# A change to a kernel

A Trainium2 kernel in Tile for eight cores. Each change is traced through the code before it is run; then its result is given, and at the end why.

## The inputs

From the reference program:

~~~python
kernel_name = 'mk_flamingo_gated_d1_seqx_r8_7691e2'
~~~

The reference program's inputs, by name, type and shape, before any split over the cores:

~~~text
x: bfloat16 [8, 56, 128]
ctx_1024: bfloat16 [8, 1500, 128]
g_xattn: bfloat16 [1]
g_ffn: bfloat16 [1]
L0_xattn_w_q: bfloat16 [128, 128]
L0_xattn_w_k: bfloat16 [128, 128]
L0_xattn_w_v: bfloat16 [128, 128]
L0_xattn_w_o: bfloat16 [128, 128]
L0_ffn_gate_w: bfloat16 [8, 128]
L0_ffn_gate_up_w: bfloat16 [8, 1024, 128]
L0_ffn_down_w: bfloat16 [8, 128, 512]
~~~

## The kernel

This version passes the check below.

~~~python
import math
from concourse import bass, mybir
BF = mybir.dt.bfloat16
F32 = mybir.dt.float32
ACTF = mybir.ActivationFunctionType
ALU = mybir.AluOpType
ENG = mybir.EngineType
T, S, D, H, HD = 56, 1500, 128, 16, 8
E, F = 8, 512
TP = 64
KS = 128
KT = 12
ROWS = [min(KS, S - k * KS) for k in range(KT)]
EPS = 1e-5
BANK = 2048
EPS2 = (0.03564453125, math.sqrt(EPS * D - 0.03564453125 ** 2))
QUARTERS = ((0, 4), (4, 8), (8, 12), (12, 16))
FIRST = ((0, 4), (4, 8), (8, 16))
LO, HI = 1e-20, 1e20
def input_shard_spec():
    sh = ("core_a", "core_b", "hbm")
    return {"x": (sh, None, None), "ctx_1024": (sh, None, None)}
def kernel(tc, ins, outs):
    nc = tc.nc
    x_in, ctx_in = ins["x"], ins["ctx_1024"]
    out = outs[0]
    pe, ve, ac, gp = nc.tensor, nc.vector, nc.scalar, nc.gpsimd
    with (
        tc.sbuf_pool(name="sb", bufs=1) as sb,
        tc.psum_pool(name="ps", bufs=1) as ps,
    ):
        def bank(name, b, n=1, dt=F32):
            per = 512 if dt == F32 else 1024
            shape = [128, per] if n == 1 else [128, n, per]
            return ps.tile(shape, dt, name=name, offset=b * BANK)
        def sbt(shape, dt, name):
            return sb.tile(shape, dt, name=name)
        with tc.manual_schedule(engines={ENG.PE, ENG.Activation, ENG.DVE, ENG.Pool, ENG.SP}):
            ac.preload_act_table_set("natural_log_exp_and_others")
            x_t = sbt([T, D], BF, "x_t")
            nc.sync.dma_start(out=x_t[:], in_=x_in[0])
            wq_t = sbt([128, 128], BF, "wq_t")
            ac.dma_start(out=wq_t[:], in_=ins["L0_xattn_w_q"][:, :])
            onesb = sbt([128, 128], BF, "onesb")
            ve.memset(onesb[:], 1.0)
            idb = sbt([128, 128], BF, "idb")
            gp.affine_select(out=idb[:], in_=onesb[:], pattern=[[-1, 128]], compare_op=ALU.is_equal, fill=0.0, base=0, channel_multiplier=1)
            wk_t = sbt([128, 128], BF, "wk_t")
            gp.dma_start(out=wk_t[:], in_=ins["L0_xattn_w_k"][:, :])
            ctxT = sbt([128, 1536], BF, "ctxT")
            nc.sync.dma_start_transpose(out=ctxT[:, 0:512], in_=ctx_in[0, 0:512, :])
            wv_t = sbt([128, 128], BF, "wv_t")
            nc.sync.dma_start(out=wv_t[:], in_=ins["L0_xattn_w_v"][:, :])
            nc.sync.dma_start_transpose(out=ctxT[:, 512:1488], in_=ctx_in[0, 512:1488, :])
            ctxT2 = sbt([128, 16], BF, "ctxT2")
            nc.sync.dma_start_transpose(out=ctxT2[:, :], in_=ctx_in[0, 1484:1500, :])
            wrm = sbt([128, 128], BF, "wrm")
            ve.memset(wrm[:], 0.5)
            ones16 = sbt([128, H], BF, "ones16")
            ve.memset(ones16[:], 1.0)
            epsb = sbt([128, 1], F32, "epsb")
            ve.memset(epsb[:], EPS)
            xT = sbt([128, 128], BF, "xT")
            ve.memset(xT[:], 0.0)
            rsb = sbt([128, 1], BF, "rsb")
            ve.memset(rsb[:], 0.0)
            cen = sbt([128, 130], BF, "cen")
            ve.memset(cen[:, 128:130], 0.0)
            ms = sbt([128, H], BF, "ms")
            gp.affine_select(out=ms[:], in_=ones16[:], pattern=[[-8, H]], compare_op=ALU.is_ge, fill=0.0, base=0, channel_multiplier=1)
            gp.affine_select(out=ms[:], in_=ms[:], pattern=[[8, H]], compare_op=ALU.is_ge, fill=0.0, base=7, channel_multiplier=-1)
            ve.tensor_scalar(out=cen[:, 0:128], in0=idb[:], scalar1=-1.0 / D, scalar2=None, op0=ALU.add)
            m16 = sbt([128, H, T], BF, "m16")
            for r in range(2):
                ac.copy(m16[:, 8 * r:8 * r + 8, :], ms[:, 8 * r:8 * r + 8].unsqueeze(2).broadcast_to([128, 8, T]))
            g_t = sbt([128, 2], BF, "g_t")
            gp.dma_start(out=g_t[:, 0:1], in_=ins["g_xattn"][:].partition_broadcast(128))
            gp.dma_start(out=g_t[:, 1:2], in_=ins["g_ffn"][:].partition_broadcast(128))
            wo_t = sbt([128, 128], BF, "wo_t")
            nc.sync.dma_start(out=wo_t[:], in_=ins["L0_xattn_w_o"][:, :])
            gw_t = sbt([E, 128], BF, "gw_t")
            nc.sync.dma_start(out=gw_t[:], in_=ins["L0_ffn_gate_w"][:, :])
            vv = sbt([128, KT, 8, 17], BF, "vv")
            gp.memset(vv[:, :, :, 16:17], 1.0)
            pbuf = [sbt([128, H, TP], BF, f"pbuf{i}") for i in range(8)]
            for i in range(8):
                gp.memset(pbuf[i][:, :, T:TP], 1.0)
            ec = sbt([128, 2], F32, "ec")
            gp.memset(ec[:], math.e ** 2)
            eg = sbt([128, 2], F32, "eg")
            onT = sbt([128, 192], BF, "onT")
            gp.memset(onT[:, 128:192], 0.0)
            yTs = sbt([128, 128], BF, "yTs")
            gp.memset(yTs[:], 0.0)
            rtb = sbt([128, 1], BF, "rtb")
            gp.memset(rtb[:], 0.0)
            mhalf = sbt([128, 1], F32, "mhalf")
            gp.memset(mhalf[:], -0.5)
            epc = sbt([128, 2], BF, "epc")
            gp.memset(epc[:], 0.0)
            for i in range(2):
                gp.memset(epc[0:1, i:i + 1], EPS2[i])
            hb = [sbt([128, 448], BF, f"hb{i}") for i in range(3)] + [sbt([128, 296], BF, f"hb3{r}") for r in range(2)]
            for h in hb[3:]:
                gp.memset(h[:, 224:296], 0.0)
            ccb = sbt([128, E], BF, "ccb")
            gp.memset(ccb[:], 0.0)
            guT = sbt([128, E * 2 * F], BF, "guT")
            gu_flat = ins["L0_ffn_gate_up_w"][:, :, :].rearrange("e f h -> (e f) h")
            for i in range(4):
                nc.sync.dma_start_transpose(out=guT[:, i * 2048:(i + 1) * 2048], in_=gu_flat[i * 2048:(i + 1) * 2048, :])
            dnT = sbt([128, 4, E * 128], BF, "dnT")
            dn_flat = ins["L0_ffn_down_w"][:, :, :].rearrange("e h f -> (e h) f")
            for a, b in ((0, 512), (512, 768), (768, 1024)):
                nc.sync.dma_start_transpose(out=dnT[:, :, a:b], in_=dn_flat[a:b, :])
            def warm(name, b, n, cols=512, w=None):
                w = bank(name, b) if w is None else w
                for _ in range(n):
                    pe.matmul(w[:, 0:cols].rearrange("p (a b) -> p a b", b=64), lhsT=wrm[:, :],
                              rhs=wrm[:, 0:64].unsqueeze(1).broadcast_to([128, cols // 64, 64]), start=True, stop=True)
            def mm(o, l, r, start=True, stop=True, **kw):
                pe.matmul(o, lhsT=l, rhs=r, start=start, stop=stop, **kw)
            wt = bank("wt", 7)
            warm("", 7, 3, w=wt)
            warm("", 7, 2, 128, w=wt)
            t_x = bank("t_x", 3, dt=BF)
            pe.transpose(t_x[:, 0:T], x_t[:], idb[0:T, 0:T])
            warm("", 7, 3, 128, w=wt)
            warm("", 7, 1, 64, w=wt)
            st = sbt([T, 6], F32, "st")
            mv = sbt([T, 2], F32, "mv")
            lnv = sbt([T, 1], F32, "lnv")
            ve.bn_stats(out=st[:], in_=x_t[:])
            ve.bn_aggr(out=mv[:], in_=st[:])
            ve.tensor_copy(xT[:, 0:T].rearrange("p (a b) -> p a b", a=2), t_x[:, 0:T].rearrange("p (b a) -> p a b", a=2))
            ac.activation(lnv[:], mv[:, 1:2], ACTF.Ln, bias=epsb[0:T, :])
            ac.activation(rsb[0:T, :], lnv[:], ACTF.Exp, scale=-0.5)
            xc_ps = bank("xc_ps", 2)
            mm(xc_ps[:, 0:T], cen[:, 0:128], xT[:, 0:T])
            t_wq = bank("t_wq", 0, dt=BF)
            pe.transpose(t_wq[:, 0:128], wq_t[:], idb[:])
            t_wk = bank("t_wk", 1, dt=BF)
            pe.transpose(t_wk[:, 0:128], wk_t[:], idb[:])
            warm("", 7, 1, 128, w=wt)
            xcT = sbt([128, T], BF, "xcT")
            ve.tensor_copy(xcT[:], xc_ps[:, 0:T])
            wqT = sbt([128, 128], BF, "wqT")
            ve.tensor_copy(wqT[:], t_wq[:, 0:128])
            wkT = sbt([128, 128], BF, "wkT")
            ac.copy(wkT[:], t_wk[:, 0:128])
            rb0 = bank("rb0", 6)
            mm(rb0[:, 0:T], rsb[:, 0:1].broadcast_to([128, 128]), idb[:, 0:T])
            meet = sbt([1, 1], BF, "meet")
            rbs = sbt([128, T], F32, "rbs")
            ve.tensor_scalar_mul(out=rbs[:], in0=rb0[:, 0:T], scalar1=1.0 / math.sqrt(HD))
            q_ps = bank("q_ps", 2)
            mm(q_ps[:, 0:T], wqT[:], xcT[:])
            warm("", 7, 2, 128, w=wt)
            kT = sbt([128, 1536], BF, "kT")
            def kproj(c, b):
                n = min(512, S - c * 512)
                kp = bank(f"kp{c}", b)
                mm(kp[:, 0:n], wkT[:], ctxT[:, c * 512:c * 512 + n])
                return kp, n
            kp0a = bank("kp0a", 5)
            mm(kp0a[:, 0:128], wkT[:], ctxT[:, 0:128])
            ac.copy(kT[:, 0:128], kp0a[:, 0:128])
            kp0b = bank("kp0b", 4)
            mm(kp0b[:, 0:384], wkT[:], ctxT[:, 128:512])
            ac.copy(kT[:, 128:512], kp0b[:, 0:384])
            t_wv = bank("t_wv", 7, dt=BF)
            pe.transpose(t_wv[:, 0:128], wv_t[:], idb[:])
            wvT = sbt([128, 128], BF, "wvT")
            warm("w2", 6, 2, 128)
            qs = sbt([128, T], BF, "qs")
            ve.tensor_copy(meet[:], q_ps[0:1, 0:1])
            ve.tensor_tensor(out=qs[:].rearrange("p (a b) -> p a b", a=2), in0=q_ps[:, 0:T].rearrange("p (a b) -> p a b", a=2),
                             in1=rbs[:].rearrange("p (b a) -> p a b", a=2), op=ALU.mult)
            qbd = sbt([128, H, T], BF, "qbd")
            for a, b in QUARTERS:
                ve.tensor_tensor(out=qbd[:, a:b, :], in0=qs[:].unsqueeze(1).broadcast_to([128, b - a, T]),
                                 in1=m16[:, a:b, :], op=ALU.mult)
            ve.tensor_copy(wvT[:], t_wv[:, 0:128])
            qb = qbd[:].rearrange("p a b -> p (a b)")
            def scores(k):
                b = 2 * (k % 3)
                n = ROWS[k]
                if k == 0:
                    s = []
                    for i, (a, h) in enumerate(FIRST):
                        s.append(bank(f"s0_{i}", (0, 5, 1)[i]))
                        for u in range(a, h, 4):
                            mm(s[i][:, (u - a) * T:(u - a + 4) * T], kT[:, 0:KS], qb[:, u * T:(u + 4) * T])
                    return s
                s = bank(f"s{k}", b, 2)
                for r in range(2):
                    mm(s[0:n, r, 0:448], kT[:, k * KS:k * KS + n], qb[:, 448 * r:448 * (r + 1)])
                return s
            def expo(k, s):
                n = ROWS[k]
                p = pbuf[k % 8]
                if k == 0:
                    for i, (a, h) in enumerate(FIRST):
                        ac.activation(p[:, a:h, 0:T], s[i][:, 0:(h - a) * T].rearrange("p (a b) -> p a b", b=T), ACTF.Exp)
                elif k == KT - 1:
                    for r in range(2):
                        ac.activation(p[0:n, 8 * r:8 * r + 8, 0:T], s[0:n, r, 0:448].rearrange("p (a b) -> p a b", b=T), ACTF.Exp)
                else:
                    ac.activation(p[0:n].rearrange("p (r a) b -> p r a b", r=2)[:, :, :, 0:T],
                                  s[0:n, :, 0:448].rearrange("p r (a b) -> p r a b", a=8), ACTF.Exp)
            def vproj(c, b):
                vp = bank(f"vp{c}", b)
                for i in range(4):
                    k = 4 * c + i
                    mm(vp[0:ROWS[k], i * 128:(i + 1) * 128], ctxT[:, k * KS:k * KS + ROWS[k]], wvT[:])
                return vp
            def vevac(c, vp):
                def cp(r, a, b_):
                    ve.tensor_copy(vv[0:r, 4 * c + a:4 * c + b_, :, 0:16], vp[0:r, a * 128:b_ * 128].rearrange("p (k c d) -> p k c d", k=b_ - a, d=16))
                if c < 2:
                    cp(128, 0, 4)
                else:
                    cp(128, 0, 3)
                    cp(ROWS[11], 3, 4)
            def attnv(k, acc):
                n = ROWS[k]
                p = pbuf[k % 8]
                for c in range(8):
                    mm(acc[:, c * 17:(c + 1) * 17], p[0:n, 2 * c:2 * c + 2, :].rearrange("p a b -> p (a b)"), vv[0:n, k, c, :],
                       start=(k == 0 and c == 0), stop=(k == KT - 1), skip_group_check=True)
            tg = sbt([128, 2], F32, "tg")
            tgh = sbt([128, 1], F32, "tgh")
            hm = sbt([128, 2], F32, "hm")
            wos = sbt([128, 1], F32, "wos")
            woN = sbt([128, 2, 128], BF, "woN")
            woC = sbt([128, 2, 130], BF, "woC")
            gp.memset(woC[:, :, 128:130], 0.0)
            hmt = sbt([128, 2], F32, "hmt")
            gms = sbt([E, 1], F32, "gms")
            gwf = sbt([E, 128], F32, "gwf")
            gwh = sbt([E, 2, 128], BF, "gwh")
            gwc = sbt([128, 2, E], BF, "gwc")
            wr = sbt([128, 2, E], BF, "wr")
            def ins_gw():
                ve.reduce_sum(out=gms[:], in_=gw_t[:], axis=mybir.AxisListType.X)
                ve.tensor_scalar_mul(out=gms[:], in0=gms[:], scalar1=1.0 / D)
                ve.tensor_scalar_sub(out=gwf[:], in0=gw_t[:], scalar1=gms[:])
                ve.tensor_copy(gwh[:, 0, :], gwf[:])
                ve.tensor_tensor(out=gwh[:, 1, :], in0=gwf[:], in1=gwh[:, 0, :], op=ALU.subtract)
            def ins_wo():
                t_wo = bank("t_wo", 7, dt=BF)
                pe.transpose(t_wo[:, 0:128], wo_t[:], idb[:])
                for i in range(2):
                    pe.transpose(t_wo[:, 128 + E * i:128 + E * i + E], gwh[:, i, :], idb[0:E, 0:E])
                ve.tensor_copy(gwc[:], t_wo[:, 128:128 + 2 * E].rearrange("p (a b) -> p a b", a=2))
                ve.reduce_sum(out=wos[:], in_=t_wo[:, 0:128], axis=mybir.AxisListType.X)
                ve.tensor_scalar_mul(out=wos[:], in0=wos[:], scalar1=1.0 / D)
                for hh in range(2):
                    ve.tensor_scalar_mul(out=woN[:, hh, :], in0=t_wo[:, 0:128], scalar1=hmt[:, hh:hh + 1])
                    ve.tensor_scalar(out=woC[:, hh, 0:128], in0=t_wo[:, 0:128], scalar1=wos[:], scalar2=hmt[:, hh:hh + 1], op0=ALU.subtract, op1=ALU.mult)
            def ins_wr():
                wr_ps = bank("wr_ps", 7)
                for i in range(2):
                    mm(wr_ps[:, 0:E], wo_t[:], gwc[:, i, :], start=(i == 0), stop=(i == 1))
                for hh in range(2):
                    ve.tensor_scalar_mul(out=wr[:, hh, :], in0=wr_ps[:, 0:E], scalar1=hmt[:, hh:hh + 1])
            def ins_g():
                ve.tensor_scalar_add(out=tg[:], in0=eg[:], scalar1=1.0)
                ve.reciprocal(tg[:], tg[:])
                ve.tensor_scalar(out=tg[:], in0=tg[:], scalar1=-2.0, scalar2=1.0, op0=ALU.mult, op1=ALU.add)
                ve.tensor_scalar_mul(out=tgh[:], in0=tg[:, 1:2], scalar1=0.5)
                ve.reduce_sum(out=hm[:], in_=ms[:].rearrange("p (c h) -> p h c", h=2), axis=mybir.AxisListType.X)
                ve.tensor_scalar_mul(out=hmt[:], in0=hm[:], scalar1=tg[:, 0:1])
            oc = bank("oc", 0)
            onat = bank("onat", 1)
            def ins_res(oc, onat, lg):
                mm(oc[:, 0:T], cen[:, 0:128], xT[:, 0:T], start=True, stop=False)
                mm(onat[:, 0:128], xT[:], idb[:], start=True, stop=False)
                for i in range(2):
                    mm(lg[:, 0:E], xT[:], gwc[:, i, :], start=(i == 0), stop=False)
            def x1n_start(x1n):
                mm(x1n[:, 0:130], xT[:], cen[:], start=True, stop=False)
                mm(x1n[:, 128:130], onesb[:], epc[:], start=False, stop=False)
            gp.tensor_tensor(out=eg[:], in0=ec[:], in1=g_t[:], op=ALU.pow)
            st_ = {}
            def sc(k):
                st_[k] = scores(k)
                expo(k, st_[k])
            sc(0)
            sc(1)
            kp1, _ = kproj(1, 6)
            ve.tensor_copy(ctxT[:, 1488:1500], ctxT2[:, 4:16])
            ve.tensor_copy(kT[:, 512:1024], kp1[:, :])
            sc(2)
            kp2, n2 = kproj(2, 7)
            ve.tensor_copy(kT[:, 1024:1500], kp2[:, 0:n2])
            sc(3)
            vevac(0, vproj(0, 6))
            sc(4)
            vevac(1, vproj(1, 7))
            sc(5)
            vevac(2, vproj(2, 6))
            ins_gw()
            ins_g()
            sc(6)
            acc = bank("acc", 6)
            attnv(0, acc)
            attnv(1, acc)
            sc(7)
            attnv(2, acc)
            attnv(3, acc)
            sc(8)
            attnv(4, acc)
            ins_wo()
            sc(9)
            attnv(5, acc)
            attnv(6, acc)
            sc(10)
            attnv(7, acc)
            ins_wr()
            lg = bank("lg", 7)
            sc(11)
            attnv(8, acc)
            ins_res(oc, onat, lg)
            attnv(9, acc)
            attnv(10, acc)
            x1n = bank("x1n", 3)
            x1n_start(x1n)
            warm("w5", 2, 1, 256)
            attnv(11, acc)
            warm("w6", 2, 4, 256)
            gl = [sbt([128, 448], BF, f"gl{i}") for i in range(4)]
            yo = sbt([T, D], BF, "yo")
            flag = sbt([1, 1], mybir.dt.int32, "flag")
            def tail(p, fast, acc, oc, onat, lg, x1n):
                ac.preload_act_table_set("gelu_and_others")
                accv = acc[:, 0:136].rearrange("p (c d) -> p c d", c=8)
                ri = sbt([128, 8], F32, p + "ri")
                ve.reciprocal(ri[:], accv[:, :, 16])
                on = sbt([128, 8, 16], BF, p + "on")
                ve.tensor_tensor(out=on[:], in0=accv[:, :, 0:16], in1=ri[:].unsqueeze(2).broadcast_to([128, 8, 16]), op=ALU.mult)
                t_on = bank(p + "t_on", 4, dt=BF)
                pe.transpose(t_on[:, 0:128], on[:].rearrange("p a b -> p (a b)"), idb[:])
                if fast:
                    warm("w7", 2, 2, 256)
                ve.tensor_copy(onT[:, 0:128], t_on[:, 0:128])
                for hh in range(2):
                    mm(x1n[:, 0:130], onT[:, hh * TP:hh * TP + 128], woC[:, hh, :], start=False, stop=(hh == 1))
                sq = sbt([T, D + 2], BF, p + "sq")
                vs = sbt([T, 1], F32, p + "vs")
                ac.activation(sq[:], x1n[0:T, 0:130], ACTF.Square, scale=1.0 / math.sqrt(D), accum_out=vs[:])
                for hh in range(2):
                    mm(lg[:, 0:E], onT[:, hh * TP:hh * TP + 128], wr[:, hh, :], start=False, stop=(hh == 1))
                for hh in range(2):
                    mm(oc[:, 0:T], woC[:, hh, 0:128], onT[:, hh * TP:hh * TP + T], start=False, stop=(hh == 1))
                for hh in range(2):
                    mm(onat[:, 0:128], onT[:, hh * TP:hh * TP + 128], woN[:, hh, :], start=False, stop=False)
                if fast:
                    f1 = sbt([128, 8], F32, "f1")
                    ve.tensor_scalar(out=f1[:], in0=ri[:], scalar1=1.0 / HI, scalar2=None, op0=ALU.is_ge)
                    f2 = sbt([128, 8], F32, "f2")
                    ve.scalar_tensor_tensor(out=f2[:], in0=ri[:], scalar=1.0 / LO, in1=f1[:], op0=ALU.is_le, op1=ALU.mult)
                    fs = sbt([128, 1], BF, "fs")
                    with nc.allow_low_precision(reason="a count of at most 8 is exact in bf16"):
                        ve.reduce_sum(out=fs[:], in_=f2[:], axis=mybir.AxisListType.X)
                gp.tensor_tensor(out=rtb[0:T, :], in0=vs[:], in1=mhalf[0:T, :], op=ALU.pow)
                dlr = sbt([T, 1], F32, p + "dlr")
                mx = sbt([T, 8], F32, p + "mx")
                ve.max(out=mx[:], in_=lg[0:T, 0:E])
                dl = sbt([T, 1], F32, p + "dl")
                ve.tensor_scalar(out=dl[:], in0=mx[:, 0:1], scalar1=mx[:, 1:2], scalar2=0.5, op0=ALU.subtract, op1=ALU.mult)
                th = sbt([T, 1], F32, p + "th")
                gp.tensor_tensor(out=dlr[:], in0=dl[:], in1=rtb[0:T, :], op=ALU.mult)
                ac.activation(th[:], dlr[:], ACTF.Tanh)
                x1c = sbt([128, T], F32, p + "x1c")
                ve.tensor_copy(x1c[:], oc[:, 0:T])
                s1 = sbt([T, E], F32, p + "s1")
                ve.tensor_scalar(out=s1[:], in0=lg[0:T, 0:E], scalar1=mx[:, 0:1], scalar2=tgh[0:T, :], op0=ALU.is_ge, op1=ALU.mult)
                s12 = sbt([T, E], F32, p + "s12")
                ve.tensor_scalar(out=s12[:], in0=lg[0:T, 0:E], scalar1=mx[:, 1:2], scalar2=tgh[0:T, :], op0=ALU.is_ge, op1=ALU.mult)
                p2 = sbt([T, E], F32, p + "p2")
                ve.scalar_tensor_tensor(out=p2[:], in0=s1[:], scalar=2.0, in1=s12[:], op0=ALU.mult, op1=ALU.subtract)
                if fast:
                    fl = bank("fl", 4)
                    mm(fl[:, 0:1], onesb[:], fs[:])
                    warm("w8", 2, 4, 256)
                rb = bank(p + "rb", 5)
                mm(rb[:, 0:T], rtb[:, 0:1].broadcast_to([128, 128]), idb[:, 0:T])
                if fast:
                    warm("w9", 2, 1, 256)
                    ve.tensor_copy(flag[:], fl[0:1, 0:1])
                x2b = sbt([128, T], BF, p + "x2b")
                ve.tensor_tensor(out=x2b[:], in0=rb[:, 0:T], in1=x1c[:], op=ALU.mult)
                ve.scalar_tensor_tensor(out=ccb[0:T, :], in0=p2[:], scalar=th[:], in1=s12[:], op0=ALU.mult, op1=ALU.add)
                if not fast:
                    xs = sbt([128, E, T], BF, p + "xs")
                    cb = bank(p + "cb", 4, dt=BF)
                    for e in range(E):
                        mm(cb[:, e * T:(e + 1) * T], ccb[:, e:e + 1].broadcast_to([128, 128]), idb[:, 0:T], is_transpose=True)
                    ve.tensor_tensor(out=xs[:], in0=cb[:, 0:E * T].rearrange("p (a b) -> p a b", b=T),
                                     in1=x2b[:].unsqueeze(1).broadcast_to([128, E, T]), op=ALU.mult)
                    with tc.For_i(0, E, 1) as e:
                        g1 = bank(p + "g1", 6)
                        u1 = bank(p + "u1", 2)
                        for fc in range(4):
                            mm(g1[:, fc * T:(fc + 1) * T], guT[:, bass.ds(e * 1024 + fc * 128, 128)], x2b[:])
                        for fc in range(4):
                            mm(u1[:, fc * T:(fc + 1) * T], guT[:, bass.ds(e * 1024 + 512 + fc * 128, 128)], xs[:, bass.ds(e, 1), :].rearrange("p a b -> p (a b)"))
                        ac.activation(gl[0][:, 0:224], g1[:, 0:224], ACTF.Gelu)
                        ve.tensor_tensor(out=hb[3][:, 0:224], in0=u1[:, 0:224], in1=gl[0][:, 0:224], op=ALU.mult)
                        for fc in range(4):
                            mm(onat[:, 0:128], hb[3][:, fc * T:fc * T + 128], dnT[:, fc, bass.ds(e * 128, 128)], start=False, stop=False)
                    ve.memset(yTs[:], 0.0)
                    mm(onat[:, 0:128], yTs[:], idb[:], start=False, stop=True)
                    ve.tensor_copy(yo[:], onat[0:T, 0:128])
                    return None
                def ffn_mm(dst, c0, e, half, rhs):
                    for fc in range(4):
                        col = e * 1024 + half * 512 + fc * 128
                        mm(dst[:, c0 + fc * T:c0 + (fc + 1) * T], guT[:, col:col + 128], rhs)
                G = [bank(f"{p}G{i}", [6, 2, 4, 5][i]) for i in range(4)]
                cbs = [bank(p + "cb0", 3, dt=BF), bank(p + "cb1", 7, dt=BF)]
                xs = sbt([128, E, T], BF, p + "xs")
                U = [bank(f"{p}U{i}", [0, 3, 6, 2][i]) for i in range(4)]
                ub = sbt([128, 448], BF, p + "ub")
                def gate(i):
                    for ei in range(2):
                        ffn_mm(G[i], 224 * ei, 2 * i + ei, 0, x2b[:])
                    ac.activation(gl[i][:], G[i][:, 0:448], ACTF.Gelu)
                def up(i):
                    for ei in range(2):
                        ffn_mm(U[i], 224 * ei, 2 * i + ei, 1, xs[:, 2 * i + ei, :])
                def cbm(lo, hi):
                    for e in range(lo, hi):
                        z = cbs[e >= 2]
                        mm(z[:, e * T:(e + 1) * T], ccb[:, e:e + 1].broadcast_to([128, 128]), idb[:, 0:T], is_transpose=True)
                gate(0)
                cbm(0, 2)
                gate(1)
                cbm(2, 8)
                for a, b in ((0, 2), (2, 4), (4, 8)):
                    ve.tensor_tensor(out=xs[:, a:b, :], in0=cbs[a >= 2][:, a * T:b * T].rearrange("p (a b) -> p a b", b=T),
                                     in1=x2b[:].unsqueeze(1).broadcast_to([128, b - a, T]), op=ALU.mult)
                up(0)
                gate(2)
                up(1)
                gate(3)
                up(2)
                up(3)
                for r in range(2):
                    ac.copy(ub[:, 224 * r:224 * r + 224], U[3][:, 224 * r:224 * r + 224])
                ok = None
                if fast:
                    ok = nc.values_load(flag[0:1, 0:1], skip_runtime_bounds_check_because="the count is only compared, never an address")
                for i in range(3):
                    ve.tensor_tensor(out=hb[i][:, 0:448], in0=U[i][:, 0:448], in1=gl[i][:, 0:448], op=ALU.mult)
                for r in range(2):
                    ve.tensor_tensor(out=hb[3 + r][:, 0:224], in0=ub[:, 224 * r:224 * r + 224],
                                     in1=gl[3][:, 224 * r:224 * r + 224], op=ALU.mult)
                yT = bank(p + "yT", 4)
                for e in range(6):
                    for fc in range(4):
                        c = ((e % 2) * 4 + fc) * T
                        mm(yT[:, 0:T], dnT[:, fc, e * 128:(e + 1) * 128], hb[e // 2][:, c:c + T],
                           start=(e == 0 and fc == 0), stop=(e == 5 and fc == 3))
                ac.copy(yTs[:, 0:T], yT[:, 0:T])
                for e in range(6, 8):
                    for fc in range(4):
                        mm(onat[:, 0:128], hb[e - 3][:, fc * T:fc * T + 128], dnT[:, fc, e * 128:(e + 1) * 128], start=False, stop=False)
                mm(onat[:, 0:128], yTs[:], idb[:], start=False, stop=True)
                ve.tensor_copy(yo[:], onat[0:T, 0:128])
                return ok
            ok = tail("", True, acc, oc, onat, lg, x1n)
            with tc.If(ok != 128 * 8, preferred_fallthrough_block=False):
                smax = sbt([128, H * T], F32, "smax")
                ve.memset(smax[:], -3.0e38)
                def rowmax(col, n):
                    for r in range(2):
                        sl = slice(448 * r, 448 * r + 448)
                        z = bank(f"z{r}", r)
                        mm(z[0:n, 0:448], kT[:, col], qb[:, sl])
                        ve.tensor_tensor(out=smax[0:n, sl], in0=z[0:n, 0:448], in1=smax[0:n, sl], op=ALU.max)
                with tc.For_i(0, KT - 1, 1) as k:
                    rowmax(bass.ds(k * KS, KS), KS)
                rowmax(slice((KT - 1) * KS, S), ROWS[KT - 1])
                idf = sbt([128, 128], F32, "idf")
                ve.tensor_copy(idf[:], idb[:])
                qmax = sbt([128, 7], F32, "qmax")
                negm = sbt([1, H * T], BF, "negm")
                for c in range(7):
                    z = bank(f"zt{c}", 2)
                    pe.transpose(z[:, 0:128], smax[:, c * 128:(c + 1) * 128], idf[:])
                    ve.reduce_max(out=qmax[:, c:c + 1], in_=z[:, 0:128], axis=mybir.AxisListType.X)
                for c in range(7):
                    z = bank(f"zr{c}", 3)
                    pe.transpose(z[0:1, 0:128], qmax[:, c:c + 1], idf[:])
                    ve.tensor_scalar_mul(out=negm[:, c * 128:(c + 1) * 128], in0=z[0:1, 0:128], scalar1=-1.0)
                acc2 = bank("acc2", 6)
                p2b = sbt([128, H, TP], BF, "p2b")
                ve.memset(p2b[:, :, T:TP], 1.0)
                def guarded(col, k, n, start=False, stop=False):
                    for r in range(2):
                        z = bank(f"y{r}", r)
                        mm(z[0:n, 0:448], kT[:, col], qb[:, 448 * r:448 * r + 448], start=True, stop=False)
                        mm(z[0:n, 0:448], onesb[0:1, 0:n], negm[:, 448 * r:448 * r + 448], start=False, stop=True)
                        ac.activation(p2b[0:n, 8 * r:8 * r + 8, 0:T], z[0:n, 0:448].rearrange("p (a b) -> p a b", a=8), ACTF.Exp)
                    for c in range(8):
                        mm(acc2[:, c * 17:(c + 1) * 17], p2b[0:n, 2 * c:2 * c + 2, :].rearrange("p a b -> p (a b)"), vv[0:n, k, c, :],
                           start=(start and c == 0), stop=stop, skip_group_check=True)
                guarded(slice((KT - 1) * KS, S), KT - 1, ROWS[KT - 1], start=True)
                with tc.For_i(0, KT - 2, 1) as k:
                    guarded(bass.ds(k * KS, KS), k, KS)
                guarded(slice((KT - 2) * KS, (KT - 1) * KS), KT - 2, KS, stop=True)
                oc2 = bank("oc2", 0)
                onat2 = bank("onat2", 1)
                lg2 = bank("lg2", 7)
                ins_res(oc2, onat2, lg2)
                x1n2 = bank("x1n2", 3)
                x1n_start(x1n2)
                tail("b", False, acc2, oc2, onat2, lg2, x1n2)
            every = sbt([T // 2, 8, 2, D], BF, "every")
            with tc.collective(replica_groups=[list(range(8))], shared_outs=[every[:]], sems=1) as cc_:
                (recv,) = cc_.sems
                inc = 0
                for i in range(2):
                    inc += cc_.remote_dma_broadcast_einops(every[:, :, i, :], yo[28 * i:28 * i + 28, :], remote_sem=recv, repeat="R p f -> S p R f")
                cc_.wait_inc(recv, inc, acquire=[every[:]])
            nc.sync.dma_start(out=out[:, :, :].rearrange("r (p two) f -> p r (two f)", two=2), in_=every[:].rearrange("p r two f -> p r (two f)"))
~~~

## The check

Each version is built for the chip and then run in the instruction-level simulator with its race detector on. The run must end, and the outputs must be finite and agree with the reference within bounds. A version can fail by a data race, a semaphore race, a deadlock, NaN or inf, wrong values, a read of memory that it has not written, or a refusal by the build. The simulator fills memory that was never written with NaN and refuses most reads of bytes that still belong to an earlier tile. Tile gives a tile its slot at its first write; tiles of one tag take their slots in the order in which the code first writes them, while other ready work may be reordered; a deadlock over slots is found when the kernel is built.

## Change 1, to the kernel above

~~~diff
--- before.py
+++ after.py
@@ -171,7 +171,7 @@
             t_wv = bank("t_wv", 7, dt=BF)
             pe.transpose(t_wv[:, 0:128], wv_t[:], idb[:])
             wvT = sbt([128, 128], BF, "wvT")
-            warm("w2", 6, 2, 128)
+            warm("w2", 6, 1, 128)
             qs = sbt([128, T], BF, "qs")
             ve.tensor_copy(meet[:], q_ps[0:1, 0:1])
             ve.tensor_tensor(out=qs[:].rearrange("p (a b) -> p a b", a=2), in0=q_ps[:, 0:T].rearrange("p (a b) -> p a b", a=2),
@@ -412,7 +412,6 @@
                             mm(onat[:, 0:128], hb[3][:, fc * T:fc * T + 128], dnT[:, fc, bass.ds(e * 128, 128)], start=False, stop=False)
                     ve.memset(yTs[:], 0.0)
                     mm(onat[:, 0:128], yTs[:], idb[:], start=False, stop=True)
-                    ve.tensor_copy(yo[:], onat[0:T, 0:128])
                     return None
                 def ffn_mm(dst, c0, e, half, rhs):
                     for fc in range(4):
@@ -468,7 +467,6 @@
                     for fc in range(4):
                         mm(onat[:, 0:128], hb[e - 3][:, fc * T:fc * T + 128], dnT[:, fc, e * 128:(e + 1) * 128], start=False, stop=False)
                 mm(onat[:, 0:128], yTs[:], idb[:], start=False, stop=True)
-                ve.tensor_copy(yo[:], onat[0:T, 0:128])
                 return ok
             ok = tail("", True, acc, oc, onat, lg, x1n)
             with tc.If(ok != 128 * 8, preferred_fallthrough_block=False):
@@ -477,7 +475,7 @@
                 def rowmax(col, n):
                     for r in range(2):
                         sl = slice(448 * r, 448 * r + 448)
-                        z = bank(f"z{r}", r)
+                        z = bank(f"z{r}", (0, 4)[r])
                         mm(z[0:n, 0:448], kT[:, col], qb[:, sl])
                         ve.tensor_tensor(out=smax[0:n, sl], in0=z[0:n, 0:448], in1=smax[0:n, sl], op=ALU.max)
                 with tc.For_i(0, KT - 1, 1) as k:
@@ -500,7 +498,7 @@
                 ve.memset(p2b[:, :, T:TP], 1.0)
                 def guarded(col, k, n, start=False, stop=False):
                     for r in range(2):
-                        z = bank(f"y{r}", r)
+                        z = bank(f"y{r}", (0, 4)[r])
                         mm(z[0:n, 0:448], kT[:, col], qb[:, 448 * r:448 * r + 448], start=True, stop=False)
                         mm(z[0:n, 0:448], onesb[0:1, 0:n], negm[:, 448 * r:448 * r + 448], start=False, stop=True)
                         ac.activation(p2b[0:n, 8 * r:8 * r + 8, 0:T], z[0:n, 0:448].rearrange("p (a b) -> p a b", a=8), ACTF.Exp)
@@ -512,12 +510,13 @@
                     guarded(bass.ds(k * KS, KS), k, KS)
                 guarded(slice((KT - 2) * KS, (KT - 1) * KS), KT - 2, KS, stop=True)
                 oc2 = bank("oc2", 0)
-                onat2 = bank("onat2", 1)
+                onat2 = onat
                 lg2 = bank("lg2", 7)
                 ins_res(oc2, onat2, lg2)
                 x1n2 = bank("x1n2", 3)
                 x1n_start(x1n2)
                 tail("b", False, acc2, oc2, onat2, lg2, x1n2)
+            ve.tensor_copy(yo[:], onat[0:T, 0:128])
             every = sbt([T // 2, 8, 2, D], BF, "every")
             with tc.collective(replica_groups=[list(range(8))], shared_outs=[every[:]], sems=1) as cc_:
                 (recv,) = cc_.sems
~~~

### Trace

1. The hunks in order.
   - `warm("w2", 6, 1, 128)`: one matmul fewer into bank 6 (tile w2).
   - Both copies `yo <- onat[0:T, 0:128]` leave `tail` (slow and fast endings).
   - `rowmax`: tiles z0, z1 move from banks 0, 1 to banks 0, 4.
   - `guarded`: tiles y0, y1 move from banks 0, 1 to banks 0, 4.
   - `onat2 = onat`: the slow path reuses tile onat in bank 1 instead of a new tile.
   - One copy `yo <- onat` is placed after the `If`, before the collective.

2. Is w2 still written, and is anything read from it? `warm` writes `w[:, 0:128]` with `start=True, stop=True`; nothing reads it. Bank 6 held rb0 earlier, read by `ve.tensor_scalar_mul(out=rbs...)`; the one remaining matmul needs the same wait as the first of the two did. Next user is kp1 in bank 6, on the same engine. Only timing changes.

3. Who holds bank 1 over time? t_wk (1), then s0_2 for `FIRST` index 2, columns 0..447 for heads 8..16, then banks 0 and 1 hold s3, s6, s9 (`2 * (k % 3)` = 0, two banks). Then `oc = bank("oc", 0)` and `onat = bank("onat", 1)`, created in the text before `sc(0)` but first written in `ins_res` after `sc(11)`. By the first-write rule onat takes its place there; s9 was read by `expo(9)` before.

4. Does any tile written between the fast onat and the final copy still take bank 1? In fast `tail`: t_on 4, w7, w8 and w9 2, fl 4, rb 5, G 6,2,4,5, cb 3,7, U 0,3,6,2, yT 4. None is 1. In the `If`: z0 0, z1 4, zt 2, zr 3, acc2 6, y 0 and 4, oc2 0, lg2 7, x1n2 3. In slow `tail`: bt_on 4, brb 5, bcb 4, bg1 6, bu1 2. None is 1. The move from bank 1 to 4 in hunks 3 and 4 is what leaves onat alive; with bank 1 retained, the later read of onat would have met another tile's bytes.

5. Does bank 4 collide? Its last fast tile is yT, written by 24 matmuls and read by `ac.copy(yTs[:, 0:T], yT[:, 0:T])`. z1 follows at rowmax. Its matmul is on PE, and the final fast onat matmul reading yTs already waits on that ACT copy. Inside the `For_i`, z1 is written by PE and read by DVE; banks 0 and 4 differ per r, as 0 and 1 did. After rowmax, y1 takes bank 4, written by PE, read by ACT; then bt_on in bank 4 after ACT's last read, whose p2b feeds attention on PE. Later bcb takes bank 4 after DVE's onT copy. Each is a tile handover of the same kind as the old one, with new releases tracked by Tile.

6. Bank 0: z0 follows U0, read by `ve.tensor_tensor(out=hb[0]...)` before yT; unchanged from before.

7. Are the accumulation bits right in onat on the slow path? `ins_res` issues `mm(onat[:, 0:128], xT[:], idb[:], start=True, stop=False)`. This clears bank 1's bits over all quadrants (128 output partitions) and overwrites, as the Trainium skill's PSUM page states for first_mm. Fast contents are gone. The slow sums then go with start=False, and `mm(onat[:, 0:128], yTs[:], idb[:], start=False, stop=True)` closes; the fast group was closed by its own stop=True. No value is inherited.

8. Is any DVE read of onat pending when the slow path restarts it? The fast copy is removed, so onat has no reader before the `If`. WAW is between PE writes only, in queue order, no row tiles. Could the builder refuse an unread result? Nothing printed shows that.

9. The copy after the `If`: `yo` is [T, D] BF, source onat[0:56, 0:128] F32 in PSUM; legal for VectorE, one PSUM input. Fast path: the last PE matmul must finish first. Branch taken: the PE matmul within the block must finish first. Both arms write the same tile, so the read depends on the pre-If write and the block. Only onat, not onat2, is named, and they are one object, so the tracker sees the same tile. A stale read from a missing dependency would need the tracker to lose a write across the `If`; other tiles, such as yo itself formerly, crossed that join to the collective in the same way, on Pool and DMA rather than DVE.

10. Does `yo` stay initialised before the broadcast? `cc_.remote_dma_broadcast_einops(... yo[28 * i:28 * i + 28, :] ...)` reads all 56 rows in two parts after the single copy. The sum `inc` and `recv` are untouched.

11. Slow-path tail reads of other tiles: yTs is zeroed by `ve.memset(yTs[:], 0.0)` after the fast PE read of it, unchanged. `return None` is unused.

12. Weighing: no definite fault. The riskiest new access is the post-If read of onat; it is closed by bank 1 having no other tile after `onat` once `(0, 4)[r]` is in place, and by the `start=True` in `ins_res` for the slow arm. A residual doubt is dependency tracking at the join. Forecast: passes.

Verdict before the run: it passes the check (chance of passing: 83 in 100).

### Result

The version passed the check.

## Why change 1 passed

A near version deadlocked:

~~~text
concourse.bass_interp.DeadlockException: Deadlock detected!
Tile z1_721 (needed by I-706, BassTileLoopBlock from kernel.py::481) is waiting for a slot of tag 'offset=2048 bytes=2048 bufs=1 align_bytes=32' of pool 'ps' (bufs=1); all of that tag's slots are held by onat_275.
If the tiles on a line above must be live at the same time, raise bufs= for their tag or give some of them another tag.
If tiles on the same bytes must be live at the same time, give one of them other bytes, for example with offset= or a larger ring window.
Core 0, ins I-725, InstMatmult from kernel.py::122 deadlocked waiting for instruction I-706, BassTileLoopBlock from kernel.py::481 to start in instruction I-725
[cut]
~~~

From that version to this one:

~~~diff
--- before.py
+++ after.py
@@ -172,5 +172,5 @@
             pe.transpose(t_wv[:, 0:128], wv_t[:], idb[:])
             wvT = sbt([128, 128], BF, "wvT")
-            warm("w2", 6, 2, 128)
+            warm("w2", 6, 1, 128)
             qs = sbt([128, T], BF, "qs")
             ve.tensor_copy(meet[:], q_ps[0:1, 0:1])
@@ -476,5 +476,5 @@
                     for r in range(2):
                         sl = slice(448 * r, 448 * r + 448)
-                        z = bank(f"z{r}", r)
+                        z = bank(f"z{r}", (0, 4)[r])
                         mm(z[0:n, 0:448], kT[:, col], qb[:, sl])
                         ve.tensor_tensor(out=smax[0:n, sl], in0=z[0:n, 0:448], in1=smax[0:n, sl], op=ALU.max)
@@ -499,5 +499,5 @@
                 def guarded(col, k, n, start=False, stop=False):
                     for r in range(2):
-                        z = bank(f"y{r}", r)
+                        z = bank(f"y{r}", (0, 4)[r])
                         mm(z[0:n, 0:448], kT[:, col], qb[:, 448 * r:448 * r + 448], start=True, stop=False)
                         mm(z[0:n, 0:448], onesb[0:1, 0:n], negm[:, 448 * r:448 * r + 448], start=False, stop=True)
~~~

The easiest place to break is bank 1. Tile `onat` is written before the `If`, rewritten through `onat2 = onat` inside it, and read after it by `ve.tensor_copy(yo[:], onat[0:T, 0:128])`. Its slot must therefore stay held across the whole `If`.

What keeps this right is `(0, 4)[r]` in `rowmax` and `guarded`: no tile inside the `If` asks for bank 1. Bank 4 is free there. Its last fast tile, `yT`, has its final read in `ac.copy(yTs[:, 0:T], yT[:, 0:T])`, before the `If`.

The near version kept `bank(f"z{r}", r)`, which puts z1 at offset 1 * 2048. Its message says tile z1_721 waits for a slot of tag 'offset=2048 ...' held by onat_275. The release of `onat` depends on the copy after the `If`, while I-706, the loop block inside the `If`, needs z1 in order to start. I-725 waits on I-706. `bank(f"y{r}", r)` would likely have met the same wait in `guarded`, but the message names only z1 (not run).

The rule comes from the message and from slot allocation: a slot passes on only after all accessors of its holder. The removed `w2` matmul plays no part. Restarting `onat` in the slow arm is sound because `ins_res` opens with `start=True`.

On a chip. No chip run of this version is shown, and a pass in the simulator leaves that open.

The trace in hindsight. Step 4 decided it: no tile written after the fast `onat` takes bank 1, once z1 and y1 sit in bank 4. Its consequence is false: "the later read of onat would have met another tile's bytes". The near version stopped with a deadlock, because the slot was never granted to z1. Step 9's "Both arms write the same tile" is also false as worded: no `Else` is printed, so one arm writes `onat`, and on fall-through the only writes precede the `If`. The dependence it draws, on the write before the `If` and on the block, is right. Step 9's closing comparison is true of the printed kernel, which passed with `yo` crossing the join, but it did not by itself show the same for a PSUM tile read by VectorE. The pass settles that the build accepts the read after the join. Whether the check's inputs entered the slow arm is not printed, so its values stay open.

To carry over. When, in a `tc.manual_schedule` region that orders all engines, as here, and with bufs=1, the last read of a tile written before an `If` moves past that `If`, list every tile first written inside the `If` that shares its bytes: each needs a slot that is released only after the block, and the build deadlocks.
